# A change to a kernel

A Trainium2 kernel in raw Bass. Each change is traced through the code before it is run; then its result is given, and at the end why.

## The inputs

The reference program's inputs, by name, type and shape:

~~~text
x: float32 [8, 128, 256]
ctx_2048: float32 [8, 128, 256]
L0_attn_Wq: float32 [2048, 256]
L0_attn_Wk: float32 [512, 256]
L0_attn_Wv: float32 [512, 256]
L0_attn_Wo: float32 [256, 2048]
L0_xattn_ssm_kernel: float32 [16, 256]
L0_xattn_D: float32 [16]
L0_ffn_W_gate: float32 [16, 256]
L0_ffn_W_qkv: float32 [768, 256]
~~~

## The kernel

This version passes the check below. Parts that the changes do not touch are left out, as marked.

~~~python
import concourse.bass as bass
from concourse import mybir
from contextlib import ExitStack
FP32 = mybir.dt.float32
BF16 = mybir.dt.bfloat16
FP32R = mybir.dt.float32r
ALU = mybir.AluOpType
ACT = mybir.ActivationFunctionType
AX = mybir.AxisListType
P = 128
NB = 8
D = 256
C = D // P
NG = 4
HG = 4
NH = NG * HG
BQ = 2
NQ = NB // BQ
TOK = BQ * P
NP = 2
UNITS = NQ * NP
STEPS = 4 * UNITS
XH = 16
HD = 8
NPAIR = HD * (HD + 1) // 2
PAIR_AT = [sum(HD - e for e in range(d)) for d in range(HD)]
FH = 16
FD = 16
FB = P // FD
FC = 4
CW = FC * FD
EPS = 1e-5
F_FIRST = 15
SLICE = C * 2 * P
ROPED = ["K", "Q0", "Q1", "Q2", "Q3"]
STAGED = ([("w", 0, i) for i in range(5)] + [("v", 0), ("v", 1)] + [("w", 1, i) for i in range(5)]
          + [("o", i) for i in range(NH // 2)])
STAGE = {piece: n for n, piece in enumerate(STAGED)}
RING = 4
SLOTS = []
for _a in range(STEPS):
    SLOTS.append(("A", _a))
    if _a >= F_FIRST:
        SLOTS.append(("F", _a - F_FIRST))
SLOTS += [("F", f) for f in range(STEPS - F_FIRST, FC * NB)]
NT = len(SLOTS)
AT = {slot: t for t, slot in enumerate(SLOTS)}
DONE_AT = [AT["A", 8 * (b // 2) + 5 + 2 * (b % 2)] + 1 for b in range(NB)]
def place(b):
    w = DONE_AT[b]
    if b < 2:
        return {"X1": (w + 1, 3), "MX": (w + 4, 1), "X2": (w + 4, 3), "GQ": (w + 5, 1), "KV": (w + 5, 2),
                "KT": (w + 6, 2)}
    g = max(w + 6, AT["F", FC * (b - 2) + FC - 1] - 2)
    return {"X1": (w + 2, 1), "MX": (w + 5, 1), "X2": (w + 6, 1), "GQ": (g, 2), "KV": (g, 3), "KT": (g + 2, 1)}
def placed(t, where):
    kind, n = SLOTS[t]
    out = []
    if kind == "A":
        u, k = divmod(n, 4)
        at = {(3, 1): ("K", u + 2), (3, 3): ("Q0", u + 2), (0, 1): ("Q1", u + 1), (0, 3): ("Q2", u + 1),
              (1, 1): ("Q3", u + 1)}.get((k, where))
        if at and at[1] < UNITS:
            out.append(at)
        if u % 2 == 1 and u + 1 < UNITS and (k, where) == (2, 3):
            out.append(("V", u // 2 + 1, 0))
        if u and u % 2 == 0 and (k, where) == (1, 3):
            out.append(("V", u // 2, 1))
        if n < XH // 2:
            out.append(("C", 2 * n + (where > 2), 1 - where % 2))
    for b in range(NB):
        out += [(name, b) for name, at in place(b).items() if at == (t, where)]
    return out
PLACES = (1, 2, 3, 4)
FRONT = ([(name, 0) for name in ROPED] + [("V", 0, 0), ("V", 0, 1), ("K", 1), ("Q0", 1)])
ITEMS = FRONT + [item for t in range(NT) for where in PLACES for item in placed(t, where)]
ITEM = {item: n for n, item in enumerate(ITEMS)}
BANK_OF = [n % 2 if n < len(FRONT) else int(item[0] not in ROPED + ["V", "KV"]) for n, item in enumerate(ITEMS)]
BEFORE = [max([m for m in range(n) if BANK_OF[m] == BANK_OF[n]], default=None) for n in range(len(ITEMS))]
def decoder_kernel(nc, xt_d, x_d, wkq_d, wv_d, wo_d, toep_d, dcoef_d, ctx_d, wf_d, cos_d, sin_d,
                   ident_d, anti_d, causal_d, blocks_d, ties_d, out_d):
    ctx = ExitStack()
    with ctx:
        def sb(name, shape, dt=FP32):
            return ctx.enter_context(nc.sbuf_tensor(name, shape, dt))
        def sem(name):
            return ctx.enter_context(nc.semaphore(name))
        x_raw = sb("x_raw", [P, C, TOK])
        x_hi = sb("x_hi", [P, C, TOK], FP32R)
        x_lo = sb("x_lo", [P, C, TOK], FP32R)
        x = sb("x", [P, NB, D])
        staged = sb("staged", [P, RING, SLICE])
        w_hi = sb("w_hi", [P, NP * 5, C, 2 * P], FP32R)
        w_lo = sb("w_lo", [P, NP * 5, C, 2 * P], FP32R)
        wv_hi = sb("wv_hi", [P, C, NG * P], FP32R)
        wv_lo = sb("wv_lo", [P, C, NG * P], FP32R)
        wo_hi = sb("wo_hi", [P, NH, D], FP32R)
        wo_lo = sb("wo_lo", [P, NH, D], FP32R)
        dcoef = sb("dcoef", [P, XH])
        y36 = sb("y36", [P, NB, C, XH, NPAIR])
        cos = sb("cos", [P, P])
        sin = sb("sin", [P, P])
        ident = sb("ident", [P, P])
        anti = sb("anti", [P, P])
        identb = sb("identb", [P, P], BF16)
        causal = sb("causal", [P, P], BF16)
        blocks = sb("blocks", [P, FC])
        ties = sb("ties", [P, FH])
        q_rope = sb("q_rope", [P, 2, HG, 2 * TOK])
        k_rope = sb("k_rope", [P, 2, 2 * TOK])
        v_tok = sb("v_tok", [P, BQ, NG * P])
        rot = sb("rot", [P, 3, 2 * TOK])
        neg_max = sb("neg_max", [P, 3, HG])
        den = sb("den", [P, 3, HG])
        rden = sb("rden", [P, 3, HG])
        prob = sb("prob", [P, 3, HG * P])
        probT = sb("probT", [P, 2, HG * P])
        head_hi = sb("head_hi", [P, 2, HG * P], FP32R)
        head_lo = sb("head_lo", [P, 2, HG * P], FP32R)
        stats_of = [sb(f"stats{n}", [P, 6]) for n in (1, 2, 3)]
        mean_var_of = [sb(f"mean_var{n}", [P, 2]) for n in (1, 2, 3)]
        var_eps_of = [sb(f"var_eps{n}", [P, 1]) for n in (1, 2, 3)]
        rstd_of = [sb(f"rstd{n}", [P, 1]) for n in (1, 2, 3)]
        half_pow = sb("half_pow", [P, 1])
        kv = sb("kv", [P, 2, C, 2 * NB, NPAIR])
        prod = kv[:, :, :, :, :].rearrange("p n c a k -> p (n c a k)")[:, 0:C * XH * HD * HD].rearrange(
            "p (a j i) -> p a j i", j=HD, i=HD)
        ctxT = sb("ctxT", [P, C, XH * NB, HD])
        wf = ctxT[:, :, :, :].rearrange("p c a i -> p (c a i)")[:, 0:C * (3 * D + FH)].rearrange(
            "p (c n) -> p c n", c=C)
        toep_at = nc.sbuf_base
        toep = sb("toep", [P, 2, 2, D])
        qf = nc.alloc_sbuf_tensor_at("qf", [P, 2, FC, P], FP32R, offset=toep_at)
        scratch = staged[:, :, :].rearrange("p r n -> p (r n)")
        kv_masked = scratch[:, 0:2 * D].rearrange("p (n d h) -> p n d h", n=2, h=FH)
        qmix = scratch[:, 2 * D:4 * D].rearrange("p (r n) -> p r n", r=2)
        mixT = scratch[:, 4 * D:6 * D].rearrange("p (r n) -> p r n", r=2)
        x2T = scratch[:, 6 * D:7 * D]
        krep = scratch[:, 7 * D:7 * D + P].rearrange("p (h d) -> p h d", d=FD)
        ksT = scratch[:, 7 * D + P:8 * D]
        causal_raw = mixT[:, 0, 0:P]
        kblock = sb("kblock", [P, 2, 2, FC, P], FP32R)
        ksT_hi = sb("ksT_hi", [P, P], FP32R)
        ksT_lo = sb("ksT_lo", [P, P], FP32R)
# ... lines 145 to 159 left out
        bank = [ctx.enter_context(nc.psum_tensor(f"bank{i}", [P, 512], FP32)) for i in range(8)]
        ring_bank = [bank[0], bank[1]]
        score_bank = [bank[2], bank[3], bank[7]]
        turn_bank, value_bank, acc_bank = bank[4], bank[5], bank[6]
        in_xt = sem("in_xt")
        in_trig = sem("in_trig")
# ... lines 166 to 230 left out
        def step_of(a):
            u, k = divmod(a, 4)
            return u, k // 2, k % 2
        def ring_of(item):
            return ring_bank[BANK_OF[ITEM[item]]]
        def wait_item(eng, item):
            eng.wait_ge(item_done, ITEM[item] + 1)
        def rope_count(u, name):
            return 5 * u + ROPED.index(name) + 1
        DVE_UNITS = UNITS
        def wait_rope(eng, count):
            if count <= 5 * DVE_UNITS:
                eng.wait_ge(rope_dve_done, count)
            else:
                eng.wait_ge(rope_pool_done, count - 5 * DVE_UNITS)
        def rope_out(u, name):
            if name == "K":
                return k_rope[:, u % 2, :]
            return q_rope[:, u % 2, int(name[1]), :]
        def wait_copied(eng, t):
            kind, n = SLOTS[t]
            if kind == "A":
                eng.wait_ge(copied_a, n + 1)
            else:
                eng.wait_ge(copied_f, n + 1)
        def wait_evicted(eng, t):
            kind, n = SLOTS[t]
            if kind == "A":
                eng.wait_ge(head_lo_done, n + 1)
            else:
                eng.wait_ge(y_copied, n + 1)
        def products(eng, b, distances):
            q = qmix[:, b % 2, :].rearrange("p (a i) -> p a i", i=HD)
            pr = prod[:, :, :, :].rearrange("p a j i -> p a (j i)")
            y = y36[:, b, :, :, :].rearrange("p c h n -> p (c h) n")
            for d in distances:
                at, n = PAIR_AT[d], HD - d
                last = eng.tensor_tensor(pr[:, :, d * HD:d * HD + (n - 1) * (HD + 1) + 1:HD + 1],
                                         y[:, :, at:at + n], q[:, :, 0:n], ALU.mult)
                if d:
                    last = eng.tensor_tensor(pr[:, :, d:d + (n - 1) * (HD + 1) + 1:HD + 1],
                                             y[:, :, at:at + n], q[:, :, d:HD], ALU.mult)
            return last
        NEAR, FAR = range(0, 3), range(3, HD)
        def pairs(eng, a, distances):
            src = ctxT[:, :, 2 * a * NB:(2 * a + 2) * NB, :]
            for d in distances:
                at, n = PAIR_AT[d], HD - d
                last = eng.tensor_tensor(kv[:, a % 2, :, :, at:at + n], src[:, :, :, 0:n], src[:, :, :, d:HD],
                                         ALU.mult)
            return last
        block = ctx.enter_context(nc.Block())
        @block.sync
        def _(sp):
            def load_stage(n):
                if n >= RING:
                    sp.wait_ge(stage_lo_done, n - RING + 1)
                piece = STAGED[n]
                if piece[0] == "w":
                    src = wkq_d[:, 5 * piece[1] + piece[2], :]
                elif piece[0] == "v":
                    src = wv_d[:, piece[1], :]
                else:
                    src = wo_d[:, piece[1], :]
                sp.dma_start(staged[:, n % RING, :], src).then_inc(in_stage[n % RING], 16)
            def load_toep(a):
                if a >= 2:
                    wait_item(sp, ("C", 2 * (a - 2) + 1, 1))
                sp.dma_start(toep[:, a % 2, :, :], toep_d[:, 2 * a:2 * a + 2, :]).then_inc(in_toep[a % 2], 16)
            def load_xt(s):
                if s:
                    sp.wait_ge(x_lo_done, s)
                sp.dma_start(x_raw[:, :, :], xt_d[:, s, :, :]).then_inc(in_xt, 16)
# ... lines 304 to 336 left out
            sp.dma_start(wf[:, :, :], wf_d).then_inc(in_ffn, 16)
            sp.wait_ge(stage_lo_done, len(STAGED))
            sp.dma_start(causal_raw, causal_d).then_inc(in_ffn, 16)
            sp.dma_start(blocks[:, :], blocks_d).then_inc(in_ffn, 16)
# ... lines 341 to 347 left out
        def _(pe):
            def ring_free(item):
                if BEFORE[ITEM[item]] is None:
                    return
                old = ITEMS[BEFORE[ITEM[item]]]
                name, args = old[0], old[1:]
                if name in ROPED:
                    pe.wait_ge(cos_done, rope_count(args[0], name))
                elif name == "V":
                    pe.wait_ge(v_done, 2 * args[0] + args[1] + 1)
                elif name == "C":
                    pe.wait_ge(conv_done, 2 * args[0] + args[1] + 1)
                elif name == "X1":
                    pe.wait_ge(qmix_done, args[0] + 1)
                elif name == "MX":
                    pe.wait_ge(ln2[0], args[0] + 1)
                elif name == "X2":
                    pe.wait_ge(x2copy_done, args[0] + 1)
                elif name == "GQ":
                    pe.wait_ge(qf_lo_done, args[0] + 1)
                elif name == "KV":
                    pe.wait_ge(masked_done, args[0] + 1)
                else:
                    pe.wait_ge(kscopy_done, args[0] + 1)
            def three(out, of_w, of_x, first=False):
                for n in range(3):
                    if first and n == 1:
                        pe.wait_ge(x_lo_done, 1)
                    if first and n == 2:
                        pe.wait_ge(stage_lo_done, 1)
                    for c in range(C):
                        last = pe.matmul(out, of_w(n, c), of_x(n, c), start=(c + n == 0),
                                         stop=(c == C - 1 and n == 2))
                return last
            def project(name, u):
                p, i = u % 2, ROPED.index(name)
                out = ring_of((name, u))
                if u < 2:
                    pe.wait_ge(stage_hi_done, STAGE["w", p, i] + 1)
                    if (u, i) != (0, 0):
                        pe.wait_ge(stage_lo_done, STAGE["w", p, i] + 1)
                if i == 0 and p == 0 and u:
                    pe.wait_ge(x_lo_done, u // 2 + 1)
                for half in range(2):
                    cols = slice(half * P, (half + 1) * P)
                    last = three(out[:, half * TOK:(half + 1) * TOK],
                                 lambda n, c: (w_lo if n == 2 else w_hi)[:, 5 * p + i, c, cols],
                                 lambda n, c: (x_lo if n == 1 else x_hi)[:, c, :],
                                 first=(u == 0 and i == 0 and half == 0))
                last.then_inc(item_done, 1)
            def project_v(s, bi):
                if s == 0 and bi == 0:
                    pe.wait_ge(stage_lo_done, STAGE["v", 1] + 1)
                toks = slice(bi * P, (bi + 1) * P)
                three(ring_of(("V", s, bi))[:, :],
                      lambda n, c: (x_lo if n == 1 else x_hi)[:, c, toks],
                      lambda n, c: (wv_lo if n == 2 else wv_hi)[:, c, :]).then_inc(item_done, 1)
            def conv(head, lb):
                a, hh = head // 2, head % 2
                if hh == 0 and lb == 0:
                    pe.wait_ge(kv_near_done, a + 1)
                    pe.wait_ge(kv_far_done, a + 1)
# ... lines 410 to 417 left out
            def turn_x(name, b, src):
                for c in range(C):
                    last = pe.transpose(ring_of((name, b))[:, c * P:(c + 1) * P], src[:, c * P:(c + 1) * P],
                                        ident[:, :])
                last.then_inc(item_done, 1)
            def gate_query(b):
                out = ring_of(("GQ", b))
                pe.wait_ge(x2copy_done, b + 1)
                if b == 0:
# ... lines 427 to 435 left out
            def kv_project(b):
                for c in range(C):
                    last = pe.matmul(ring_of(("KV", b))[:, :], x2T[:, c * P:(c + 1) * P], wf[:, c, D:3 * D],
                                     start=(c == 0), stop=(c == C - 1))
                last.then_inc(item_done, 1)
            def key_turn(b):
                pe.wait_ge(krep_done, b + 1)
                pe.transpose(ring_of(("KT", b))[:, 0:P], krep[:, :, :].rearrange("p h d -> p (h d)"),
                             ident[:, :]).then_inc(item_done, 1)
            def fill(item):
                name, n = item[0], item[1]
                ring_free(item)
                if name in ROPED:
                    project(name, n)
                elif name == "V":
                    project_v(n, item[2])
                elif name == "C":
                    conv(n, item[2])
                elif name == "X1":
                    pe.wait_ge(ln1[5], n + 1)
                    turn_x("X1", n, x[:, n, :])
                elif name == "MX":
                    pe.wait_ge(mixT_done, n + 1)
                    turn_x("MX", n, mixT[:, n % 2, :])
                elif name == "X2":
                    pe.wait_ge(ln2[5], n + 1)
                    turn_x("X2", n, x[:, n, :])
                elif name == "GQ":
                    gate_query(n)
                elif name == "KV":
                    kv_project(n)
                else:
                    key_turn(n)
            def fills(t, where):
                for item in placed(t, where):
                    fill(item)
            def scores(t):
                kind, n = SLOTS[t]
                out = score_bank[t % 3]
                if t >= 3:
                    pe.wait_ge(exp_done, t - 2)
                if kind == "A":
                    u, bi, gi = step_of(n)
                    wait_rope(pe, rope_count(u, "Q1" if gi == 0 else "Q3"))
                    for h in range(HG):
                        at = (h % 2) * TOK + bi * P
                        last = pe.matmul(out[:, h * P:(h + 1) * P],
                                         q_rope[:, u % 2, 2 * gi + h // 2, at:at + P],
                                         k_rope[:, u % 2, gi * TOK + bi * P:gi * TOK + bi * P + P],
                                         start=True, stop=True)
                else:
                    b, c = divmod(n, FC)
                    if n == 0:
                        pe.wait_ge(mask_done, 1)
# ... lines 490 to 495 left out
                    last = pe.matmul(out[:, :].rearrange("p (h k) -> p h k", k=P), identb[:, :],
                                     causal[:, :].unsqueeze(1).to_broadcast([P, FC, P]),
                                     start=False, stop=True)
                last.then_inc(scores_done, 1)
            def turn(t):
                kind, n = SLOTS[t]
                if kind == "A":
                    pe.wait_ge(norm_done, n + 1)
                else:
                    pe.wait_ge(exp_done, t + 1)
                if t:
                    wait_copied(pe, t - 1)
                for h in range(HG):
                    last = pe.transpose(turn_bank[:, h * P:(h + 1) * P], prob[:, t % 3, h * P:(h + 1) * P],
                                        ident[:, :])
                last.then_inc(turn_done, 1)
            def values(t):
                kind, n = SLOTS[t]
                wait_copied(pe, t)
                if t:
                    wait_evicted(pe, t - 1)
                if kind == "A":
                    u, bi, gi = step_of(n)
                    g = 2 * (u % 2) + gi
                    if u % 2 == 0 and gi == 0:
                        pe.wait_ge(v_done, BQ * (u // 2) + bi + 1)
                    last = pe.matmul(value_bank[:, :], v_tok[:, bi, g * P:(g + 1) * P], probT[:, t % 2, :],
                                     start=True, stop=True)
                else:
                    b, c = divmod(n, FC)
                    if c == 0:
                        pe.wait_ge(vext_done, b + 1)
# ... lines 528 to 532 left out
            def output(a):
                u, bi, gi = step_of(a)
                s, g = u // 2, 2 * (u % 2) + gi
                pe.wait_ge(head_lo_done, a + 1)
                if s == 0 and bi == 0:
                    pe.wait_ge(stage_lo_done, STAGE["o", 2 * g + 1] + 1)
                if gi == 0 and a:
                    pe.wait_ge(acc_done, a // 2)
                for h in range(HG):
                    own = slice(h * P, (h + 1) * P)
                    for n, (hp, wp) in enumerate(((head_hi, wo_hi), (head_hi, wo_lo), (head_lo, wo_hi))):
                        last = pe.matmul(acc_bank[:, 0:D], hp[:, a % 2, own], wp[:, HG * g + h, :],
                                         start=(gi + h + n == 0), stop=(gi == 1 and h == HG - 1 and n == 2))
                last.then_inc(wo_done, 1)
            pe.wait_ge(x_hi_done, 1)
            fill(("K", 0))
            fill(("Q0", 0))
            fill(("Q1", 0))
            fill(("Q2", 0))
            scores(0)
            fill(("Q3", 0))
            fill(("V", 0, 0))
            scores(1)
            fill(("V", 0, 1))
            scores(2)
            fill(("K", 1))
            pe.wait_ge(in_ident, 16)
            turn(0)
            fill(("Q0", 1))
            for t in range(NT):
                if t + 3 < NT:
                    scores(t + 3)
                fills(t, 1)
                if t + 1 < NT:
                    turn(t + 1)
                fills(t, 2)
                values(t)
                fills(t, 3)
                if t and SLOTS[t - 1][0] == "A":
                    output(SLOTS[t - 1][1])
                fills(t, 4)
        @block.scalar
        def _(act):
            for n in range(3):
                act.dma_start(staged[:, n, :], wkq_d[:, n, :]).then_inc(in_stage[n], 16)
            def split_x(s):
                act.wait_ge(in_xt, 16 * s + 16)
                if s:
                    wait_item(act, ("Q3", 2 * s - 1))
                    wait_item(act, ("V", s - 1, 1))
                act.copy(x_hi[:, :, :], x_raw[:, :, :]).then_inc(x_hi_done, 1)
            def split_stage(n):
                piece = STAGED[n]
                src = staged[:, n % RING, :]
                act.wait_ge(in_stage[n % RING], 16 * (n // RING) + 16)
                if piece[0] == "w":
                    dst = w_hi[:, 5 * piece[1] + piece[2], :, :].rearrange("p c n -> p (c n)")
                elif piece[0] == "v":
                    dst = wv_hi[:, piece[1], :]
                else:
                    dst = wo_hi[:, 2 * piece[1]:2 * piece[1] + 2, :].rearrange("p h n -> p (h n)")
                act.copy(dst, src).then_inc(stage_hi_done, 1)
            def rotate(name, u):
                count = rope_count(u, name)
                src = ring_of((name, u))
                wait_item(act, (name, u))
                if count > 3:
                    wait_rope(act, count - 3)
                H2 = P // 2
                own = rot[:, (count - 1) % 3, :]
                act.copy(own[0:H2, :], src[H2:P, :])
                act.copy(own[H2:P, :], src[0:H2, :]).then_inc(rot_done, 1)
            def copy_v(s, bi):
                wait_item(act, ("V", s, bi))
                if s:
                    act.wait_ge(values_done, AT["A", 8 * (s - 1) + 4 + 2 * bi + 1] + 1)
                act.copy(v_tok[:, bi, :], ring_of(("V", s, bi))[:, :]).then_inc(v_done, 1)
            def conv_copy(head, lb):
                wait_item(act, ("C", head, lb))
                act.copy(y36[:, :, lb, head, :],
                         ring_of(("C", head, lb))[:, 0:NB * NPAIR].rearrange("p (b n) -> p b n", b=NB)
                         ).then_inc(conv_done, 1)
            def exps(t):
# ... lines 616 to 618 left out
                for h in range(HG):
                    own = slice(h * P, (h + 1) * P)
                    if SLOTS[t][0] == "A":
                        last = act.activation(prob[:, t % 3, own], score_bank[t % 3][:, own], ACT.Exp,
                                              bias=neg_max[:, t % 3, h:h + 1],
                                              accum_out=den[:, t % 3, h:h + 1])
                    else:
                        last = act.activation(prob[:, t % 3, own], score_bank[t % 3][:, own], ACT.Exp,
                                              bias=neg_max[:, t % 3, h:h + 1])
                last.then_inc(exp_done, 1)
            def copy_prob(t):
                act.wait_ge(turn_done, t + 1)
                if t >= 2:
                    act.wait_ge(values_done, t - 1)
                act.copy(probT[:, t % 2, :], turn_bank[:, :]).then_inc(copied_f, 1)
            def evict_values(t):
                kind, n = SLOTS[t]
                act.wait_ge(values_done, t + 1)
                if kind == "A":
                    if n >= 2:
                        act.wait_ge(wo_done, n - 1)
                    act.copy(head_hi[:, n % 2, :], value_bank[:, :]).then_inc(head_hi_done, 1)
                else:
                    b, c = divmod(n, FC)
                    if c == 0 and b >= 2:
                        act.wait_ge(ynorm_done, b - 1)
                    act.copy(ysum[:, b % 2, FC * c:FC * c + FC, :],
                             value_bank[:, 0:FC * (FD + 1)].rearrange("p (h d) -> p h d", h=FC)
                             ).then_inc(y_copied, 1)
            def mix_query(b):
                wait_item(act, ("X1", b))
                if b == 0:
                    act.wait_ge(stage_lo_done, len(STAGED))
                if b >= 2:
                    act.wait_ge(prod_done, b - 1)
                act.copy(qmix[:, b % 2, :], ring_of(("X1", b))[:, 0:D]).then_inc(qmix_done, 1)
            def x2_copy(b):
                wait_item(act, ("X2", b))
                if b:
                    wait_item(act, ("KV", b - 1))
                act.copy(x2T, ring_of(("X2", b))[:, 0:D]).then_inc(x2copy_done, 1)
            def gate_copy(b):
                wait_item(act, ("GQ", b))
                if b:
                    act.wait_ge(gscore_done, b)
                act.mul(gate[:, :], ring_of(("GQ", b))[:, D:D + FH], -1.0).then_inc(gate_done, 1)
            def query_hi(b):
                if b >= 2:
                    act.wait_ge(scores_done, AT["F", FC * (b - 2) + FC - 1] + 1)
                queries = ring_of(("GQ", b))[:, 0:D].rearrange("p (n t) -> p n t", t=P)
                for r in range(2):
                    own = slice(CW * r, CW * (r + 1))
                    last = act.mul(qf[own, b % 2, r::2, :], queries[own, :, :], FD ** -0.5)
                last.then_inc(qf_hi_done, 1)
            def gate_exp(b):
                act.wait_ge(gneg_done, b + 1)
                if b:
                    act.wait_ge(gprob_done, b)
                act.activation(gexp[:, :], gate[:, :], ACT.Exp, bias=gneg[:, 0:1], scale=-1.0,
                               accum_out=gsum[:, 0:1]).then_inc(gexp_done, 1)
            def key_copy(b):
                wait_item(act, ("KT", b))
                if b:
                    act.wait_ge(kblock_lo_done, b)
                act.copy(ksT, ring_of(("KT", b))[:, 0:P])
                act.copy(ksT_hi[:, :], ring_of(("KT", b))[:, 0:P]).then_inc(kscopy_done, 1)
            def block_keys_hi(b):
                act.wait_ge(kscopy_done, b + 1)
                if b == 0:
                    act.wait_ge(in_ffn, 64)
                if b >= 2:
                    act.wait_ge(scores_done, AT["F", FC * (b - 2) + FC - 1] + 1)
                for c in range(FC):
                    last = act.activation(kblock[:, b % 2, 0, c, :], ksT_hi[:, :].bitcast(FP32), ACT.Copy,
                                          scale=blocks[:, c:c + 1])
                last.then_inc(kblock_hi_done, 1)
            def take(item):
                name, n = item[0], item[1]
                if name in ROPED:
                    rotate(name, n)
                elif name == "V":
                    copy_v(n, item[2])
                elif name == "C":
                    conv_copy(n, item[2])
                elif name == "X1":
                    mix_query(n)
                elif name == "X2":
                    x2_copy(n)
                elif name == "GQ":
                    gate_copy(n)
                    query_hi(n)
                elif name == "KT":
                    key_copy(n)
                    block_keys_hi(n)
            def takes(t, where):
                for item in placed(t, where):
                    take(item)
            split_x(0)
# ... lines 717 to 737 left out
            rotate("Q0", 1)
            for t in range(NT):
                takes(t, 1)
                if t == 0:
                    split_stage(10)
                    split_stage(11)
                if t + 1 < NT and SLOTS[t + 1][0] == "F":
                    copy_prob(t + 1)
                if t + 3 < NT:
                    exps(t + 3)
                takes(t, 2)
                evict_values(t)
                takes(t, 3)
                takes(t, 4)
                for b in range(NB):
                    if t == place(b)["KV"][0]:
                        gate_exp(b)
                if t < 4:
                    split_stage(12 + 2 * t)
                    split_stage(13 + 2 * t)
                for s in range(1, NQ):
                    if t == AT["A", 8 * s - 6]:
                        split_x(s)
        @block.vector
        def _(dve):
            dve.memset(half_pow[:, :], -0.5)
            dve.memset(vext[:, :, FD:FD + 1], 1.0).then_inc(const_set, 1)
            def split_x(s):
                dve.wait_ge(x_hi_done, s + 1)
                dve.tensor_tensor(x_lo[:, :, :], x_raw[:, :, :], x_hi[:, :, :].bitcast(FP32), ALU.subtract
                                  ).then_inc(x_lo_done, 1)
            def split_stage(n):
                piece = STAGED[n]
                src = staged[:, n % RING, :]
                if piece[0] == "w":
                    own = 5 * piece[1] + piece[2]
                    hi, lo = (w[:, own, :, :].rearrange("p c n -> p (c n)") for w in (w_hi, w_lo))
                elif piece[0] == "v":
                    hi, lo = wv_hi[:, piece[1], :], wv_lo[:, piece[1], :]
                else:
                    heads = slice(2 * piece[1], 2 * piece[1] + 2)
                    hi, lo = (w[:, heads, :].rearrange("p h n -> p (h n)") for w in (wo_hi, wo_lo))
                dve.wait_ge(stage_hi_done, n + 1)
                dve.tensor_tensor(lo, src, hi.bitcast(FP32), ALU.subtract).then_inc(stage_lo_done, 1)
            def four(t_ap):
                return t_ap.rearrange("p (b t) -> p b t", t=P)
            def take_cos(name, u):
                count = rope_count(u, name)
                dve.wait_ge(rot_done, count)
                if u >= 2:
                    last = 3 if name == "K" else 2 + int(name[1]) // 2
                    dve.wait_ge(scores_done, AT["A", 4 * (u - 2) + last] + 1)
                dve.tensor_tensor(four(rope_out(u, name)), four(ring_of((name, u))[:, :]),
                                  cos[:, :].unsqueeze(1).to_broadcast([P, 4, P]), ALU.mult
                                  ).then_inc(cos_done, 1)
            def add_sin(name, u):
                count = rope_count(u, name)
                dve.wait_ge(cos_done, count)
                dve.wait_ge(sin_done, count)
                dve.tensor_tensor(rope_out(u, name), rope_out(u, name), rot[:, (count - 1) % 3, :], ALU.add
                                  ).then_inc(rope_dve_done, 1)
            def add_skip(a):
                dve.wait_ge(in_toep[a % 2], 16 * (a // 2) + 16)
                for hh in range(2):
                    last = dve.scalar_tensor_tensor(toep[:, a % 2, hh, 0:P], anti[:, :],
                                                    dcoef[:, 2 * a + hh:2 * a + hh + 1],
                                                    toep[:, a % 2, hh, 0:P], ALU.mult, ALU.add)
                last.then_inc(toep_done, 1)
            def row_max(t):
                dve.wait_ge(scores_done, t + 1)
                dve.tensor_reduce(neg_max[:, t % 3, :],
                                  score_bank[t % 3][:, :].rearrange("p (h k) -> p h k", h=HG),
                                  axis=AX.X, op=ALU.max, negate=True).then_inc(max_done, 1)
            def invert(t):
                dve.wait_ge(exp_done, t + 1)
                dve.reciprocal(rden[:, t % 3, :], den[:, t % 3, :]).then_inc(rden_done, 1)
            def copy_prob(t):
                dve.wait_ge(turn_done, t + 1)
                if t >= 2:
                    dve.wait_ge(values_done, t - 1)
                dve.tensor_copy(probT[:, t % 2, :], turn_bank[:, :]).then_inc(copied_a, 1)
            def head_low(a):
                dve.wait_ge(head_hi_done, a + 1)
                dve.tensor_tensor(head_lo[:, a % 2, :], value_bank[:, :], head_hi[:, a % 2, :].bitcast(FP32),
                                  ALU.subtract).then_inc(head_lo_done, 1)
            def accumulate(a):
                u, bi, gi = step_of(a)
                b = BQ * (u // 2) + bi
                dve.wait_ge(wo_done, a + 1)
                if a == 1:
                    dve.wait_ge(in_x, 16)
                dve.tensor_tensor(x[:, b, :], acc_bank[:, 0:D], x[:, b, :], ALU.add).then_inc(acc_done, 1)
            def first_stats(b):
                dve.wait_ge(acc_done, 4 * (b // BQ) + 3 + b % BQ)
                dve.bn_stats(stats_of[0][:, :], x[:, b, :]).then_inc(ln1[1], 1)
            def pairs_near(a):
                if a >= 2:
                    wait_item(dve, ("C", 2 * (a - 2) + 1, 1))
                pairs(dve, a, range(0, 4)).then_inc(kv_near_done, 1)
            def norm_stats(n, ln, b, src):
                dve.wait_ge(ln[0], b + 1)
                dve.bn_stats(stats_of[n][:, :], src).then_inc(ln[1], 1)
            def norm_aggr(n, ln, b):
                dve.wait_ge(ln[1], b + 1)
                dve.bn_aggr(mean_var_of[n][:, :], stats_of[n][:, :]).then_inc(ln[2], 1)
            def norm_eps(n, ln, b):
                dve.wait_ge(ln[2], b + 1)
                dve.tensor_scalar(var_eps_of[n][:, :], mean_var_of[n][:, 1:2], EPS, None, ALU.add
                                  ).then_inc(ln[3], 1)
            def norm_apply(n, ln, b, src, out):
                dve.wait_ge(ln[4], b + 1)
                dve.tensor_scalar(out, src, mean_var_of[n][:, 0:1], rstd_of[n][:, 0:1],
                                  ALU.subtract, ALU.mult).then_inc(ln[5], 1)
            def mix_sum(b):
                dve.wait_ge(prod_done, b + 1)
                if b >= 2:
                    wait_item(dve, ("MX", b - 2))
                dve.tensor_reduce(mixT[:, b % 2, :], prod[:, :, :, :], axis=AX.X, op=ALU.add
                                  ).then_inc(mixT_done, 1)
            def add_mix(b):
                wait_item(dve, ("MX", b))
                dve.tensor_tensor(x[:, b, :], ring_of(("MX", b))[:, 0:D], x[:, b, :], ALU.add
                                  ).then_inc(ln2[0], 1)
                norm_stats(1, ln2, b, x[:, b, :])
            def query_lo(b):
                dve.wait_ge(qf_hi_done, b + 1)
                queries = ring_of(("GQ", b))[:, 0:D].rearrange("p (n t) -> p n t", t=P)
                for r in range(2):
                    own, other = slice(CW * r, CW * (r + 1)), slice(CW * (1 - r), CW * (2 - r))
                    last = dve.scalar_tensor_tensor(qf[other, b % 2, r::2, :], queries[own, :, :], FD ** -0.5,
                                                    qf[own, b % 2, r::2, :].bitcast(FP32),
                                                    ALU.mult, ALU.subtract)
                last.then_inc(qf_lo_done, 1)
            def gating(b):
# ... lines 872 to 878 left out
                dve.wait_ge(gscore_done, b + 1)
                dve.tensor_reduce(gbest[:, 0:1], gscore[:, :], axis=AX.X, op=ALU.max
                                  ).then_inc(gbest_done, 1)
                dve.wait_ge(gbest_done, b + 1)
                dve.tensor_scalar(chosen[:, :], gscore[:, :], gbest[:, 0:1], None, ALU.is_equal
                                  ).then_inc(chosen_done, 1)
            def masked(b):
                dve.wait_ge(chosen_done, b + 1)
                wait_item(dve, ("KV", b))
                dve.tensor_tensor(kv_masked[:, :, :, :],
                                  ring_of(("KV", b))[:, :].rearrange("p (n d h) -> p n d h", n=2, h=FH),
                                  chosen[:, :].unsqueeze(1).unsqueeze(2).to_broadcast([P, 2, FD, FH]),
                                  ALU.mult).then_inc(masked_done, 1)
            def share(b):
# ... lines 893 to 898 left out
                if b:
                    wait_item(dve, ("KT", b - 1))
                dve.tensor_copy(krep[:, :, :], kv_shared[:, 0, :].unsqueeze(1).to_broadcast([P, FB, FD])
                                ).then_inc(krep_done, 1)
# ... lines 903 to 905 left out
            def y_scale(b):
                dve.wait_ge(y_copied, FC * b + FC)
                dve.reciprocal(yden[:, :], ysum[:, b % 2, :, FD]).then_inc(yden_done, 1)
                dve.wait_ge(yden_done, b + 1)
                dve.tensor_tensor(ynorm[:, :, :], ysum[:, b % 2, :, 0:FD],
                                  yden[:, :].unsqueeze(2).to_broadcast([P, FH, FD]), ALU.mult
                                  ).then_inc(ynorm_done, 1)
            def add_ffn(b):
                dve.wait_ge(ynorm_done, b + 1)
                dve.tensor_tensor(y_flat, y_flat, x[:, b, :], ALU.add).then_inc(ln3[0], 1)
                norm_stats(2, ln3, b, y_flat)
            def take(item):
                name, n = item[0], item[1]
                if name in ROPED:
                    take_cos(name, n)
                elif name == "MX":
                    add_mix(n)
                elif name == "GQ":
                    query_lo(n)
                    gating(n)
                elif name == "KV":
                    masked(n)
            def takes(t, where):
                for item in placed(t, where):
                    take(item)
            def sums(t, where):
                for item in placed(t, where):
                    if item[0] in ROPED and item[1] < DVE_UNITS:
                        add_sin(*item)
            split_x(0)
# ... lines 936 to 957 left out
            add_skip(0)
            split_stage(7)
            invert(0)
            row_max(1)
            split_stage(8)
            invert(1)
            row_max(2)
            take_cos("K", 1)
            copy_prob(0)
            split_stage(9)
            take_cos("Q0", 1)
            add_sin("K", 1)
            add_sin("Q0", 1)
            for t in range(NT):
                kind, n = SLOTS[t]
                ends = [b for b in range(NB) if t == DONE_AT[b] + 1]
                mixes = [b for b in range(NB) if t == place(b)["MX"][0]]
                shares = [b for b in range(NB) if t == place(b)["KV"][0] + 1]
                outs = [b for b in range(NB) if t == AT["F", FC * b + FC - 1] + 1]
                if t + 2 < NT and SLOTS[t + 2][0] == "A":
                    invert(t + 2)
                for a in range(1, STEPS, 2):
                    if t == AT["A", a] + 2:
                        accumulate(a)
                for b in ends:
                    first_stats(b)
                if t + 3 < NT:
                    row_max(t + 3)
                for b in ends:
                    norm_aggr(0, ln1, b)
                for b in shares:
                    share(b)
                for b in ends:
                    norm_eps(0, ln1, b)
                if t + 1 < NT and SLOTS[t + 1][0] == "A":
                    copy_prob(t + 1)
                takes(t, 1)
                if t == 0:
                    split_stage(10)
                    split_stage(11)
                for b in ends:
                    norm_apply(0, ln1, b, x[:, b, :], x[:, b, :])
                for b in mixes:
                    norm_aggr(1, ln2, b)
                takes(t, 2)
                for b in mixes:
                    norm_eps(1, ln2, b)
                sums(t, 1)
                for b in outs:
                    y_scale(b)
                if kind == "A":
                    head_low(n)
                for b in mixes:
                    norm_apply(1, ln2, b, x[:, b, :], x[:, b, :])
                for b in outs:
                    add_ffn(b)
                takes(t, 3)
                for b in outs:
                    norm_aggr(2, ln3, b)
                for b in range(NB):
                    if t == place(b)["MX"][0] - 1:
                        mix_sum(b)
                for b in outs:
                    norm_eps(2, ln3, b)
                if kind == "A" and n + 1 < XH // 2:
                    pairs_near(n + 1)
                    add_skip(n + 1)
                sums(t, 3)
                if t < 4:
                    split_stage(12 + 2 * t)
                    split_stage(13 + 2 * t)
                for s in range(1, NQ):
                    if t == AT["A", 8 * s - 6]:
                        split_x(s)
                if t == AT["A", XH // 2]:
                    dve.wait_ge(in_ffn, 64)
                    dve.wait_ge(in_ident, 16)
                    dve.tensor_copy(causal[:, :], causal_raw)
                    dve.tensor_copy(identb[:, :], ident[:, :]).then_inc(mask_done, 1)
                for b in outs:
                    norm_apply(2, ln3, b, y_flat, x[:, b, :])
            b = NB - 1
            y_scale(b)
            add_ffn(b)
            norm_aggr(2, ln3, b)
            norm_eps(2, ln3, b)
            norm_apply(2, ln3, b, y_flat, x[:, b, :])
        @block.gpsimd
        def _(pool):
            def times_sin(name, u):
                count = rope_count(u, name)
                own = rot[:, (count - 1) % 3, :]
                pool.wait_ge(rot_done, count)
                pool.tensor_tensor(own.rearrange("p (b t) -> p b t", t=P), own.rearrange("p (b t) -> p b t", t=P),
                                   sin[:, :].unsqueeze(1).to_broadcast([P, 4, P]), ALU.mult
                                   ).then_inc(sin_done, 1)
                if u >= DVE_UNITS:
                    pool.wait_ge(cos_done, count)
                    pool.wait_ge(sin_done, count)
                    pool.tensor_tensor(rope_out(u, name), rope_out(u, name), own, ALU.add
                                       ).then_inc(rope_pool_done, 1)
            def pairs_far(a):
                if a >= 2:
                    wait_item(pool, ("C", 2 * (a - 2) + 1, 1))
                pairs(pool, a, range(4, HD)).then_inc(kv_far_done, 1)
            def normalize(t):
                n = SLOTS[t][1]
                pool.wait_ge(rden_done, n + 1)
                own = prob[:, t % 3, :].rearrange("p (h k) -> p h k", h=HG)
                pool.tensor_tensor(own, own, rden[:, t % 3, :].unsqueeze(2).to_broadcast([P, HG, P]),
                                   ALU.mult).then_inc(norm_done, 1)
            def power(n, ln, b):
                pool.wait_ge(ln[3], b + 1)
                pool.tensor_tensor(rstd_of[n][:, :], var_eps_of[n][:, :], half_pow[:, :], ALU.pow
                                   ).then_inc(ln[4], 1)
            def mix_products(b, distances):
                if distances[0] == 0:
                    pool.wait_ge(qmix_done, b + 1)
                    if b == 0:
                        wait_item(pool, ("C", XH - 1, 1))
                        pool.wait_ge(conv_done, 2 * XH)
                    else:
                        pool.wait_ge(mixT_done, b)
                last = products(pool, b, distances)
                if distances[-1] == HD - 1:
                    last.then_inc(prod_done, 1)
            def block_keys_lo(b):
                if b == 0:
                    pool.wait_ge(in_ffn, 64)
                pool.wait_ge(kscopy_done, b + 1)
                pool.tensor_tensor(ksT_lo[:, :], ksT, ksT_hi[:, :].bitcast(FP32), ALU.subtract
                                   ).then_inc(ks_lo_done, 1)
                if b >= 2:
                    pool.wait_ge(scores_done, AT["F", FC * (b - 2) + FC - 1] + 1)
                pool.wait_ge(ks_lo_done, b + 1)
                pool.tensor_tensor(kblock[:, b % 2, 1, :, :],
                                   ksT_lo[:, :].bitcast(FP32).unsqueeze(1).to_broadcast([P, FC, P]),
                                   blocks[:, :].unsqueeze(2).to_broadcast([P, FC, P]), ALU.mult
                                   ).then_inc(kblock_lo_done, 1)
            def takes(t, where):
                for item in placed(t, where):
                    if item[0] in ROPED:
                        times_sin(*item)
            pool.wait_ge(in_trig, 32)
            for name in ROPED:
                times_sin(name, 0)
            pool.wait_ge(in_ctx, 16)
# ... lines 1105 to 1109 left out
            times_sin("Q0", 1)
            for t in range(NT):
                kind, n = SLOTS[t]
                if t + 2 < NT and SLOTS[t + 2][0] == "A":
                    normalize(t + 2)
                for b in range(NB):
                    if t == DONE_AT[b] + 1:
                        power(0, ln1, b)
                takes(t, 1)
                for b in range(NB):
                    if t == place(b)["MX"][0]:
                        power(1, ln2, b)
                takes(t, 3)
                for b in range(NB):
                    if t == AT["F", FC * b + FC - 1] + 1:
                        power(2, ln3, b)
                for b in range(NB):
                    if t == DONE_AT[b] + 2:
                        mix_products(b, NEAR)
                    if t == DONE_AT[b] + 3:
                        mix_products(b, FAR)
                    if t == place(b)["KT"][0]:
                        block_keys_lo(b)
                if kind == "A" and n + 1 < XH // 2:
                    pairs_far(n + 1)
            power(2, ln3, NB - 1)
def _layouts(a):
# ... lines 1137 to 1139 left out
    L = {}
# ... lines 1141 to 1160 left out
    root = float(P) ** -0.25
    sign = np.where(np.arange(P) < P // 2, -1.0, 1.0)[:, None]
    L["cos"] = (np.cos(angle).astype(np.float64) * root).astype(f)
    L["sin"] = (np.sin(angle).astype(np.float64) * root * sign).astype(f)
    L["ident"] = np.eye(P, dtype=f)
    L["anti"] = np.eye(P, dtype=f)[::-1]
    L["causal"] = np.where(np.tril(np.ones((P, P))) > 0, 0.0, -1e30).astype(f)
    L["blocks"] = (np.arange(P)[:, None] % CW // FD == np.arange(FC)[None, :]).astype(f)
    L["ties"] = np.broadcast_to(np.arange(FH, 0, -1).astype(f)[None, :], (P, FH))
    return {k: np.ascontiguousarray(v) for k, v in L.items()}
def kernel(**inputs):
    import concourse.bacc as bacc
# ... lines 1173 to 1176 left out
    for name, a in _layouts(inputs).items():
        arrays[f"in_{name}"] = a
        args.append(nc.dram_tensor(f"in_{name}", a.shape, mybir.dt.from_np(a.dtype),
                                   kind="ExternalInput").ap())
    out = nc.dram_tensor("out", (NB, P, D), FP32, kind="ExternalOutput").ap()
    decoder_kernel(nc, *args, out)
    result = run_bass_kernel_spmd(nc, [arrays], core_ids=[0])
    return result.results[0]["out"]
~~~

## The check

Each version is built for the chip and then run in the instruction-level simulator with its race detector on. The run must end, and the outputs must be finite and agree with the reference within bounds. A version can fail by a data race, a semaphore race, a deadlock, NaN or inf, wrong values, a read of memory that it has not written, or a refusal by the build. The simulator fills memory that was never written with NaN and refuses most reads of bytes that still belong to an earlier tile.

## Change 1, to the kernel above

~~~diff
--- before.py
+++ after.py
@@ -30,7 +30,7 @@
 FC = 4
 CW = FC * FD
 EPS = 1e-5
-F_FIRST = 15
+F_FIRST = 18
 SLICE = C * 2 * P
 ROPED = ["K", "Q0", "Q1", "Q2", "Q3"]
 STAGED = ([("w", 0, i) for i in range(5)] + [("v", 0), ("v", 1)] + [("w", 1, i) for i in range(5)]
@@ -49,10 +49,10 @@
 def place(b):
     w = DONE_AT[b]
     if b < 2:
-        return {"X1": (w + 1, 3), "MX": (w + 4, 1), "X2": (w + 4, 3), "GQ": (w + 5, 1), "KV": (w + 5, 2),
-                "KT": (w + 6, 2)}
-    g = max(w + 6, AT["F", FC * (b - 2) + FC - 1] - 2)
-    return {"X1": (w + 2, 1), "MX": (w + 5, 1), "X2": (w + 6, 1), "GQ": (g, 2), "KV": (g, 3), "KT": (g + 2, 1)}
+        return {"X1": (w + 2, 2), "MX": (w + 5, 1), "X2": (w + 6, 2), "GQ": (w + 6, 4), "KV": (w + 7, 2),
+                "KT": (w + 8, 2)}
+    g = max(w + 9, AT["F", FC * (b - 2) + FC - 1] - 1) if b < NB - 2 else w + 7
+    return {"X1": (w + 2, 1), "MX": (g - 2, 1), "X2": (g - 1, 2), "GQ": (g, 2), "KV": (g + 1, 1), "KT": (g + 2, 2)}
 def placed(t, where):
     kind, n = SLOTS[t]
     out = []
@@ -75,7 +75,26 @@
 FRONT = ([(name, 0) for name in ROPED] + [("V", 0, 0), ("V", 0, 1), ("K", 1), ("Q0", 1)])
 ITEMS = FRONT + [item for t in range(NT) for where in PLACES for item in placed(t, where)]
 ITEM = {item: n for n, item in enumerate(ITEMS)}
-BANK_OF = [n % 2 if n < len(FRONT) else int(item[0] not in ROPED + ["V", "KV"]) for n, item in enumerate(ITEMS)]
+def fill_banks():
+    own, free, clock = [], [0, 0], 0
+    def fill(item):
+        nonlocal clock
+        length, held = {"V": (14, 7), "C": (4, 6), "KV": (9, 9), "GQ": (7, 20)}.get(
+            item[0], (14, 21) if item[0] in ROPED else (3, 6))
+        bank = int(free[1] < free[0])
+        clock = max(clock, free[bank]) + length
+        free[bank] = clock + held
+        own.append(bank)
+    for item in FRONT:
+        fill(item)
+    for t in range(NT):
+        clock += 9
+        for where, length in zip(PLACES, (4, 9, 14 if t and SLOTS[t - 1][0] == "A" else 0, 0)):
+            for item in placed(t, where):
+                fill(item)
+            clock += length
+    return own
+BANK_OF = fill_banks()
 BEFORE = [max([m for m in range(n) if BANK_OF[m] == BANK_OF[n]], default=None) for n in range(len(ITEMS))]
 def decoder_kernel(nc, xt_d, x_d, wkq_d, wv_d, wo_d, toep_d, dcoef_d, ctx_d, wf_d, cos_d, sin_d,
                    ident_d, anti_d, causal_d, blocks_d, ties_d, out_d):
@@ -1034,6 +1053,7 @@
                     dve.wait_ge(in_ident, 16)
                     dve.tensor_copy(causal[:, :], causal_raw)
                     dve.tensor_copy(identb[:, :], ident[:, :]).then_inc(mask_done, 1)
+                takes(t, 4)
                 for b in outs:
                     norm_apply(2, ln3, b, y_flat, x[:, b, :])
             b = NB - 1
~~~

### Trace

**Step 1. The hunks, in order.**
- `F_FIRST` goes 15 → 18. It alters `SLOTS`, `AT` and `DONE_AT`, and so counts built from `AT` (`scores_done`, `values_done`).
- `place(b)` moves X1, MX, X2, GQ, KV and KT. Through `place(b)["MX"][0]` and `["KV"][0]` it also moves `mix_sum`, `norm_aggr(1)`, `power(1)`, `gate_exp` and `share`. It touches `mixT`, `qmix`, `prod`, `x2T`, `qf`, `kblock` and the ring banks.
- `fill_banks()` replaces the fixed bank rule. It touches `bank[0]`, `bank[1]`, `BANK_OF` and `BEFORE`.
- `takes(t, 4)` is added on the vector queue, touching `query_lo` and `gating`.

**Step 2. Slots by hand.** A0 to A17 sit at 0..17. From A18 on, A_a is at 2a-18 and F_f at 2f+19 up to F13. So A18=18, F0=19, A19=20, F1=21, A20=22, F2=23, A21=24, F3=25, ..., A31=44, F13=45. F14 to F31 are at 46..63, and `NT` is 64.

`DONE_AT` becomes 6, 8, 14, 16, 25, 29, 41, 45.

**Step 3. Places by hand.**
- b=0: X1 (8,2), MX (11,1), X2 (12,2), GQ (12,4), KV (13,2), KT (14,2).
- b=1: X1 (10,2), MX (13,1), X2 (14,2), GQ (14,4), KV (15,2), KT (16,2).
- b=2: g = max(14+9, 25-1) = 24, so X1 (16,1), MX (22,1), X2 (23,2), GQ (24,2), KV (25,1), KT (26,2).
- b=3: g = max(25, 33-1) = 32, so X1 (18,1), MX (30,1), KT (34,2).
- b=7: g = 45+7 = 52, MX (50,1), KT (54,2).

**Step 4. Are the keys ready before the F scores?** `scores(t + 3)` for F0 (slot 19) is issued at t=16, after KT(0) at 14. F8 (slot 35) is issued at 32, after KT(2) at 26. F28 (slot 60) is issued at 57, after KT(7) at 54. In the reuse direction, `query_hi(7)` waits for scores of F23 (slot 55), issued at the head of iteration 52, before GQ(7) at (52,2). These placements are consistent.

**Step 5. Can two items meet in one ring bank?** The FRONT walk of `fill_banks` gives: K0 bank 0 (free 35), Q0 bank 1 (49), Q1 bank 0 (70), Q2 bank 1 (84), Q3 bank 0 (105), V bank 1 (105), V bank 0 (126), K1 bank 1 (154), Q0 of unit 1 bank 0. That equals the old `n % 2`.

For later items any choice of bank is covered, because `BEFORE` is rebuilt from `BANK_OF` and `ring_free` waits on the last reader of each kind, `qf_lo_done` for GQ and `ln2[0]` for MX among them. No unordered bank access comes from this hunk.

**Step 6. Is `takes(t, 4)` complete and single?** At place 4 stand only C items, which the vector `take` ignores, and GQ for b=0 and 1. For GQ(0), PE waits `x2copy_done` 1, which ACT gives in `takes(12, 2)`. ACT then runs `query_hi(0)` in its own `takes(12, 4)`, and `query_lo(0)` waits `qf_hi_done` 1. `masked(0)` at (13,2) follows `chosen`. The added call is needed and harmless. Part of `gating` and `gate_query` is left out, so nothing is claimed about those lines.

**Step 7. Does the gpsimd queue still get `mixT_done` in time?** `prod` is one buffer, so `mix_products` holds this for b > 0:

`pool.wait_ge(mixT_done, b)`

It is issued at `t == DONE_AT[b] + 2`. `mixT_done` rises only in `mix_sum`, at `t == place(b)["MX"][0] - 1` on the vector queue.
- b=1: gpsimd waits for 1 at the end of iteration 10. `mix_sum(0)` is in vector iteration 10, and what the vector queue needs before it (`sums(10, 1)`) comes from gpsimd `takes(10, 1)`, already issued. It proceeds.
- b=2: gpsimd waits for 2 at iteration 16. `mix_sum(1)` is at 12. It proceeds.
- b=3: gpsimd waits for 3 at iteration 16+2 = 18. `mix_sum(2)` is at 22-1 = 21.

With the old numbers, F3 was at 22, MX(2) at 14+5 = 19 and `mix_sum(2)` at 18, the same iteration. The gap of three is new. `DONE_AT + 2` on gpsimd was not changed with MX.

**Step 8. Can the vector queue get from 18 to 21 while gpsimd stands at the end of 18?** Iteration 19 is F0: nothing roped is placed and `invert(21)` is skipped.

Iteration 20 is A19, with u=4, k=3. `placed(20, 1)` gives `("K", 6)`, since 6 < `UNITS`. `takes(20, 1)` runs `take_cos("K", 6)`. Then `sums(20, 1)` runs `add_sin("K", 6)`, because 6 < `DVE_UNITS` = 8:

`dve.wait_ge(sin_done, count)` with count = 5·6+0+1 = 31.

The 31st `sin_done` comes from gpsimd `takes(20, 1)` → `times_sin("K", 6)`, behind the wait of iteration 18 on the same instruction stream. Vector therefore stands in iteration 20 with `sin_done` at 30, and `mixT_done` stays at 2. Gpsimd needs 3. The cycle is closed.

**Step 9. Is there another way out?** Gpsimd cannot pass its own wait, because an engine has one instruction stream and semaphores alone join the engines (the Trainium skill's "Trainium Architecture — The Big Picture"). No other printed line raises `mixT_done` or `sin_done`.

A second link closes it even without K6. Vector iteration 21 does `copy_prob(22)` (slot 22 is A20) before `mix_sum(2)`. It waits for `turn(22)`, which waits for `norm_done` 21, and `normalize(22)` sits in gpsimd iteration 20.

**Step 10. The rest, briefly.** b=4 has a like gap: `mix_products(4)` at 27 wants `mixT_done` 4, and `mix_sum(3)` is at 29. `share(5)` at 48 still precedes `gating(6)` at (48,2). The `vext` lines in `share` are left out and nothing is rested on them. `causal_raw` is read at t=8, before `mix_sum(0)` writes `mixT` at 10. `AT["A", 18]` is 18, where both `split_x(3)` calls still match. No space changes.

**Step 11. Weighing.** No race, bad operand or unwritten read appears in the iterations before 18. The cycle of steps 7 and 8 does not depend on timing: gpsimd at iteration 18 waits for `mixT_done` 3, and vector at iteration 20 waits for `sin_done` 31. PE and ACT then run dry behind them. The forecast is a deadlock.

Verdict before the run: it deadlocks (chance of passing: 3 in 100).

### Result

The version deadlocked.

~~~text
DeadlockException: Deadlock detected!
simulate(): machine quiescent with 19 timeline(s) still parked — deadlock:
  core 0 I-122: parked on SemWait { wait: SyncWait { sync_type: semaphore, id: 161, ant_name: Some("ln3_out"), wait_mode: sem_ge_imm, wait_value: Some(1), wait_reg: None }, receive_overhead_ns: 0 }
  core 0 I-1397: parked on SemWait { wait: SyncWait { sync_type: semaphore, id: 134, ant_name: Some("norm_done"), wait_mode: sem_ge_imm, wait_value: Some(21), wait_reg: None }, receive_overhead_ns: 12 }
  core 0 I-3037: parked on SemWait { wait: SyncWait { sync_type: semaphore, id: 131, ant_name: Some("max_done"), wait_mode: sem_ge_imm, wait_value: Some(25), wait_reg: None }, receive_overhead_ns: 4 }
  core 0 I-4255: parked on SemWait { wait: SyncWait { sync_type: semaphore, id: 124, ant_name: Some("sin_done"), wait_mode: sem_ge_imm, wait_value: Some(31), wait_reg: None }, receive_overhead_ns: 7 }
  core 0 I-5072: parked on SemWait { wait: SyncWait { sync_type: semaphore, id: 164, ant_name: Some("mixT_done"), wait_mode: sem_ge_imm, wait_value: Some(3), wait_reg: None }, receive_overhead_ns: 35 }
[cut]
~~~

## Trying a fix

Steps 7 and 8 found this: `mixT_done` 3 is gpsimd's wait in `mix_products(3)` at 18, `sin_done` 31 the vector's for K6; `norm_done` 21 is the turn of A20. `mix_products` must follow the moved `MX`, for every later block too, block 4 included.

~~~diff
--- before.py
+++ after.py
@@ -1145,7 +1145,7 @@
                         power(2, ln3, b)
                 for b in range(NB):
-                    if t == DONE_AT[b] + 2:
+                    if t == place(b)["MX"][0] - 3:
                         mix_products(b, NEAR)
-                    if t == DONE_AT[b] + 3:
+                    if t == place(b)["MX"][0] - 2:
                         mix_products(b, FAR)
                     if t == place(b)["KT"][0]:
~~~

The near products now start at 8, 10, 19, 27, 35, 41, 43, 47, and the sums stand at 10, 12, 21, 29, 37, 43, 45, 49. Each wait for the previous sum falls in its iteration or later, and the far half precedes its own sum. `mix_query` still gets `prod_done` in time. Block 6 is tightest: it waits at the end of 43 for that iteration's sum, as block 1 does at 10. Later bank choices and left-out lines remain a risk. Chance of passing: 86 in 100.

The patched version passed the check.

The run confirms that the cycle is gone and that the version passes; it was not run on a chip. The patch cures the fault and adds no wait. It gives up the early start of the products: blocks 2 to 5 move from 16, 18, 27, 31 to 19, 27, 35, 41. "for every later block too" is too wide: blocks 6 and 7 stay at 43 and 47. "must follow" is too strong, since the sum's place could have been moved instead.

## Why change 1 failed

The rule is in the code: streams run in order and semaphores alone join them, so a wait must not stand ahead of work that its own producer needs. A chip would hang too (not run). Before the change, the sum of a block from 2 on stood at `DONE_AT` + 4, of an earlier one at + 3. Neighbouring blocks finish at least two slots apart, so no sum came after the next products' iteration, `DONE_AT` + 2.

The trace in hindsight. The forecast was right, and by the real cause. Steps 7 and 8 decided it.

One aside in step 7 is false: "what the vector queue needs before it (`sums(10, 1)`) comes from gpsimd `takes(10, 1)`". Slot 10 is A10, k = 2, where nothing roped is placed, so both calls do nothing; the conclusion for b = 1 stands.

Step 5's "any choice of bank is covered" holds against unordered access, not against a deadlock. K2 and a C item both stand at (3,1). In one bank, the second fill would wait for `take_cos`, which follows `copy_prob(4)` on the vector queue, and `turn(4)` follows both fills.

The second gap, named in step 10, was never reached in the failing run. Block 5 had one too, 31 against 37, which the trace leaves out. In the patched version these read 35 against 29 and 41 against 37. Its pass also shows that the new places, banks and `takes(t, 4)` of steps 4 to 6 pass the simulator together; none was tested alone.

To carry over. When a schedule table moves one stage, recompute the iteration of every producer keyed to that stage against each consumer keyed to another anchor. If the producer comes in the same iteration or later, look for anything its engine must first get, directly or through another engine, from work that stands behind the wait.
